# A change to a kernel

A Trainium2 kernel in raw Bass. Each change is traced through the code before it is run; then its result is given, and at the end why.

## The inputs

From the reference program:

~~~python
kernel_name = 'mk_decoder_preln_d1_seqx_r8_1f55f2'
~~~

The reference program's inputs, by name, type and shape:

~~~text
x: float32 [4, 256, 256]
ctx_512: float32 [4, 1601, 64]
L0_attn_wq: float32 [2048, 256]
L0_attn_wk: float32 [512, 256]
L0_attn_wv: float32 [512, 256]
L0_attn_wo: float32 [256, 2048]
L0_xattn_Wq: float32 [256, 256]
L0_xattn_Wkv_expand: float32 [512, 64]
L0_xattn_Wout: float32 [256, 256]
L0_ffn_w_gate: float32 [256, 1024]
L0_ffn_w_up: float32 [256, 1024]
L0_ffn_w_down: float32 [1024, 256]
~~~

## The kernel

This version passes the check below. Parts that the changes do not touch are left out, as marked.

~~~python
from contextlib import ExitStack
import numpy as np
import concourse.bass as bass
from concourse import mybir
ALU = mybir.AluOpType
# ... lines 6 to 11 stand in the diff
KT = D // P
TT = S // P
H, KV, HD = 32, 8, 64
R = H // KV
HALF = HD // 2
WIN = 32
QB = 32
NQB = S // QB
WK = QB + WIN
PAIRS = KV // 2
GROUPS = KV // 4
QG = GROUPS * R
RG = QG + GROUPS
XH, XD, L = 16, 16, 64
HG = XH * XD // P
# ... lines 27 to 32 stand in the diff
EPS = 1e-5
# ... lines 34 to 47 stand in the diff
        n = NEXT_USES.index(name)
        return n % NM, n // NM
    last = isinstance(b, int) and b == B - 1
    n = (LAST_USES if last else USES).index(name)
    before = len([m for m in range(len(NEXT_USES)) if m % NM == n % NM])
    per = len([m for m in range(len(USES)) if m % NM == n % NM])
# ... lines 54 to 57 left out
def build(nc, x, ctxT, wqk, wv, wo, xwq, xwk, xwv, xwo, wgu, wd, trig, masks, ident, rowmask, out):
    es = ExitStack()
    with es:
        def sb(name, shape, dt=F32):
            return es.enter_context(nc.sbuf_tensor(name, shape, dt))
        def sem(name):
            return es.enter_context(nc.semaphore(name))
        wqk_sb = sb("wqk_sb", [P, KT, RG, 2, P])
        wv_sb = sb("wv_sb", [P, KT, KV * HD])
        wo_sb = sb("wo_sb", [P, PAIRS, R, D])
        xwq_sb = sb("xwq_sb", [P, KT, D])
# ... lines 69 to 75 stand in the diff
        mask_f = sb("mask_f", [P, 2 * WK + P])
        ident_sb = sb("ident_sb", [P, P])
# ... lines 78 to 95 stand in the diff
        total = sb("total", [P, ND, 8])
        inv = sb("inv", [P, ND, 8])
        pT = sb("pT", [P, 2, 512])
        ctx_sb = sb("ctx_sb", [L, S])
        k2T = sb("k2T", [P, HG, S])
        k2d = sb("k2d", [P, HG, HPT, S])
# ... lines 102 to 110 stand in the diff
        s_ident = sem("s_ident")
        s_trig = sem("s_trig")
        s_masks = sem("s_masks")
# ... lines 114 to 121 stand in the diff
        s_zero = sem("s_zero")
        s_cbf = sem("s_cbf")
# ... lines 124 to 127 left out
        s_var = sem("s_var")
        s_rstd = sem("s_rstd")
# ... lines 130 to 135 stand in the diff
        s_exp = sem("s_exp")
        s_sum = sem("s_sum")
        s_inv = sem("s_inv")
        s_norm = sem("s_norm")
# ... lines 140 to 146 left out
        s_mag = sem("s_mag")
        s_beats = sem("s_beats")
# ... lines 149 to 152 left out
        def bank(name, b):
            k, _ = ring_use(name, b)
            return ps[:, BANK_M + k, :]
        def half_banks(name, b):
            return bank(name, b).rearrange("p (t n) -> p t n", t=2)
        def wait_filled(eng, name, b):
            k, n = ring_use(name, b)
            eng.wait_ge(s_filled[k], n + 1)
# ... lines 161 to 172 stand in the diff
            def load_x(b):
                return x[b].rearrange("(t p) d -> p t d", p=P)
            sp.dma_start(x_ln[:], load_x(0)).then_inc(s_xln, 16)
            sp.dma_start(ident_sb[:], ident).then_inc(s_ident, 16)
            for g in (QG, QG + 1):
                sp.dma_start(wqk_sb[:, :, g], wqk[:, :, g]).then_inc(s_wk, 16)
            sp.dma_start(trig_sb[:], trig).then_inc(s_trig, 16)
            sp.dma_start(wv_sb[:], wv).then_inc(s_wv, 16)
            for g in range(0, QG, 2):
                sp.dma_start(wqk_sb[:, :, g:g + 2], wqk[:, :, g:g + 2]).then_inc(s_wq, 16)
            sp.dma_start(mask_f[:], masks).then_inc(s_masks, 16)
            sp.dma_start(rowmask_sb[:], rowmask).then_inc(s_masks, 16)
            sp.dma_start(xwk_sb[:], xwk).then_inc(s_xw, 16)
            sp.dma_start(xwv_sb[:], xwv).then_inc(s_xw, 16)
            sp.dma_start(ctx_sb[:], ctxT[0]).then_inc(s_ctx, 16)
            sp.dma_start(x_res[:], load_x(0)).then_inc(s_xres, 16)
# ... lines 189 to 201 stand in the diff
                if b + 1 < B:
                    sp.wait_ge(s_out, 16 * (b + 1))
                    sp.dma_start(x_res[:], load_x(b + 1)).then_inc(s_xres, 16)
            sp.wait_ge(s_out, 16 * B)
        @block.tensor
        def _(pe):
            def claim(name, b):
# ... lines 209 to 221 stand in the diff
                claim(name, b)
                o = half_banks(name, b)
                for half in range(2):
                    for k in range(KT):
                        mm = pe.matmul(o[:, half, :], wqk_sb[:, k, g, half, :], xnT[:, 0, k, :],
                                       start=(k == 0), stop=(k == KT - 1))
                mm.then_inc(filled(name, b), 1)
            def v_tile(name, b, t):
                claim(name, b)
                for k in range(KT):
                    mm = pe.matmul(bank(name, b), xnT[:, 0, k, t * P:(t + 1) * P], wv_sb[:, k, :],
                                   start=(k == 0), stop=(k == KT - 1))
                mm.then_inc(filled(name, b), 1)
            def unit_scores(b, i):
# ... lines 236 to 255 left out
                else:
# ... lines 257 to 268 left out
                    mm = pe.matmul(o, q2T[:, h0 // HPT, tile * P:(tile + 1) * P],
                                   k2d[:, h0 // HPT, h0 % HPT:h0 % HPT + n, 0:(tile + 1) * P],
                                   start=False, stop=True, skip_group_check=True)
                mm.then_inc(s_score, 1)
            def unit_transpose(b, i):
                u = UNITS * b + i
                pe.wait_ge(s_norm, u + 1)
                if not (isinstance(b, int) and u < 2):
                    pe.wait_ge(s_pT, u - 1)
                for c in range(4):
                    mm = pe.transpose(ps[:, BANK_PT + i % 2, c * P:(c + 1) * P],
                                      prob[:, i % ND, c * P:(c + 1) * P], ident_sb[:])
                mm.then_inc(s_tr, 1)
            def unit_values(b, i):
                u = UNITS * b + i
                pe.wait_ge(s_pT, u + 1)
# ... lines 285 to 292 stand in the diff
                        pe.wait_ge(s_oT, NQB * b + i)
                    for p in range(PAIRS):
                        mm = pe.matmul(ps[:, BANK_O, p * P:(p + 1) * P], vb[:, i, p, :], pT_i[:, p, :],
                                       start=True, stop=True)
# ... lines 297 to 303 stand in the diff
                    for pair in range(2 - tile):
                        quad = (h0 + 2 * pair) % HPT // 2
                        o = ps[32 * quad:32 * quad + 32, BANK_O, :].rearrange("p (g s) -> p g s", g=HG)
                        n = 0
                        for h in range(2):
                            for kt in range(tile + 1):
                                c = (2 * pair + h) if tile == 0 else 2 * h + kt
                                mm = pe.matmul(o[:, h0 // HPT, tile * P:(tile + 1) * P],
# ... lines 312 to 314 left out
                mm.then_inc(s_av, 1)
            def window_out(b, t):
                if t == 0:
                    claim("wo", b)
                pe.wait_ge(s_oT, NQB * b + NQB // TT * (t + 1))
                n = 0
                for p in range(PAIRS):
                    for r in range(R):
                        mm = pe.matmul(half_banks("wo", b)[:, t, :], qs[:, p, t * P:(t + 1) * P, r],
                                       wo_sb[:, p, r, :], start=(n == 0), stop=(n == H // 2 - 1))
# ... lines 325 to 332 stand in the diff
                                   start=True, stop=True)
                mm.then_inc(filled("xk", b), 1)
                claim("xv", b)
                for t in range(TT):
                    mm = pe.matmul(half_banks("xv", b)[:, t, :], ctx_sb[:, t * P:(t + 1) * P], xwv_sb[:],
                                   start=True, stop=True)
                mm.then_inc(filled("xv", b), 1)
            def cross_q(b):
                claim("xq", b)
                wait_drained(pe, "ln2", b)
                for g in range(HG):
                    for k in range(KT):
                        mm = pe.matmul(half_banks("xq", b)[:, g, :], xwq_sb[:, k, g * P:(g + 1) * P],
                                       xnT[:, 1, k, :], start=(k == 0), stop=(k == KT - 1))
                mm.then_inc(filled("xq", b), 1)
            def cross_out(b):
                claim("out", b)
                pe.wait_ge(s_o2T, b + 1)
                for t in range(TT):
                    for g in range(HG):
                        mm = pe.matmul(half_banks("out", b)[:, t, :], o2T[:, g, t * P:(t + 1) * P],
                                       xwo_sb[:, g, :], start=(g == 0), stop=(g == HG - 1))
                mm.then_inc(filled("out", b), 1)
            def gate_up(b, c, j):
                for w, name in enumerate(("gate", "up")):
# ... lines 358 to 366 stand in the diff
                    claim("down", b)
                for j in range(4):
                    pe.wait_ge(s_kept, 4 * (FC * b + c) + j + 1)
                    for t in range(TT):
                        mm = pe.matmul(half_banks("down", b)[:, t, :], hidden[:, c, j, t * P:(t + 1) * P],
                                       wd_sb[:, c * 4 + j, :], start=(c == 0 and t == 0 and j == 0),
                                       stop=(c == FC - 1 and j == 3), skip_group_check=True)
                if c == FC - 1:
                    mm.then_inc(filled("down", b), 1)
            def batch(b, more):
# ... lines 377 to 386 stand in the diff
                        wait_drained(pe, "ln1", b)
                        rope_group("k0", b, QG)
                    if i == 9:
# ... lines 390 to 407 stand in the diff
                    if LAG_T <= i < XU + LAG_T:
                        unit_transpose(b, NQB + i - LAG_T)
                    if i in X_FILL and more:
# ... lines 411 to 431 stand in the diff
            rope_group("k1", None, QG + 1)
            pe.wait_ge(s_wv, 16)
            v_tile("v0", None, 0)
            v_tile("v1", None, 1)
            pe.wait_ge(s_wq, 16 * (QG // 2))
            for g in range(QG):
                rope_group(f"q{g}", None, g)
            pe.wait_ge(s_cbf, 2)
# ... lines 440 to 452 stand in the diff
                dve.wait_ge(s_stats, n)
                for t in range(TT):
                    ins = dve.bn_aggr(moments[:, which, t, :], stats[:, which, t, :])
                ins.then_inc(s_mom, 1)
                dve.wait_ge(s_mom, n)
# ... lines 458 to 465 stand in the diff
                wait_filled(dve, name, b)
                if n > 2:
                    dve.wait_ge(s_addP, pool_sums(n - 2))
# ... lines 469 to 477 stand in the diff
                cos, sin = rope[:, ring, 0], rope[:, ring, 1]
                if g < QG:
                    G, r = g // R, g % R
                    for up in range(2):
                        rows = slice(64 * up, 64 * up + 64)
                        ins = dve.tensor_tensor(qs[64:128, 2 * G + up, :, r], cos[rows, 1, :], sin[rows, 0, :],
                                                ALU.add)
                else:
                    G = g - QG
                    for i in range(4):
                        rows = slice(32 * i, 32 * i + 32)
                        to = 64 + 32 * (i % 2)
                        ins = dve.tensor_tensor(kd[to:to + 32, 2 * G + i // 2, i % 2, WIN:], cos[rows, 1, :],
                                                sin[rows, 0, :], ALU.add)
                ins.then_inc(s_addV, 1)
            def unit_shape(i):
                return dict(g=8 if i < NQB else (4 if i - NQB < XU0 else 2))
            def unit_max(b, i):
# ... lines 496 to 499 left out
                if i >= NQB:
                    dve.tensor_reduce(mx[:, i % ND, 0:g], src, AX.X, ALU.max, negate=True).then_inc(s_max, 1)
                    return
                dve.tensor_reduce(mx[:, i % ND, 0:g], src, AX.X, ALU.max).then_inc(s_max, 1)
# ... lines 504 to 506 left out
                dve.tensor_tensor(prob[:, i % ND, :].rearrange("p (g k) -> p g k", g=g), src,
                                  mx[:, i % ND, 0:g].unsqueeze(2).broadcast_to([P, g, 512 // g]),
                                  ALU.subtract).then_inc(s_sub, 1)
            def unit_sum(b, i):
# ... lines 511 to 517 left out
                    dve.wait_ge(s_sum, NQB * b + i + 1)
# ... lines 519 to 526 stand in the diff
            def chunk_values(b, c, j):
                wait_filled(dve, f"up{c}{j}", b)
                wait_drained(dve, f"gate{c}{j}", b)
                h = hidden[:, c, 2 * j:2 * j + 2, :]
                dve.tensor_tensor(h, h, half_banks(f"up{c}{j}", b), ALU.mult)\
                   .then_inc(drained(f"up{c}{j}", b), 1)
            def sparsify(b, c):
                n = FC * b + c + 1
                dve.wait_ge(s_mag, n)
                dve.tensor_tensor(beats[:, 0:2, :], mag[:, 0::2, :], mag[:, 1::2, :], ALU.is_ge)
                dve.tensor_tensor(beats[:, 2:4, :], mag[:, 0:2, :], mag[:, 2:4, :], ALU.is_ge)
                dve.tensor_tensor(beats[:, 4, :], mag[:, 0, :], mag[:, 3, :], ALU.is_ge)
                dve.tensor_tensor(beats[:, 5, :], mag[:, 1, :], mag[:, 2, :], ALU.is_ge).then_inc(s_beats, 1)
                dve.wait_ge(s_beats, n)
                b01, b23, b02, b13, b03, b12 = (beats[:, k, :] for k in range(6))
                dve.tensor_tensor(part[:, 0:2, :], beats[:, 2:4, :], beats[:, 4:6, :], ALU.add)
                dve.tensor_tensor(part[:, 2, :], b02, b12, ALU.add)
                dve.tensor_tensor(part[:, 3, :], b13, b03, ALU.add).then_inc(s_part, 1)
                dve.wait_ge(s_part, n)
                dve.tensor_tensor(wins[:, 0, :], part[:, 0, :], b01, ALU.add)
                dve.tensor_tensor(wins[:, 1, :], part[:, 1, :], b01, ALU.subtract)
                dve.tensor_tensor(wins[:, 2, :], b23, part[:, 2, :], ALU.subtract)
                dve.tensor_tensor(wins[:, 3, :], part[:, 3, :], b23, ALU.add).then_inc(s_wins, 1)
                dve.wait_ge(s_wins, n)
                for j, (op, least) in enumerate(((ALU.is_ge, 2.0), (ALU.is_ge, 1.0), (ALU.is_ge, 0.0),
                                                 (ALU.is_le, 1.0))):
                    dve.scalar_tensor_tensor(hidden[:, c, j, :], wins[:, j, :], least, hidden[:, c, j, :],
                                             op, ALU.mult).then_inc(s_kept, 1)
            def add_out(b):
                wait_filled(dve, "down", b)
                dve.tensor_tensor(x_res[:], half_banks("down", b), x_res[:], ALU.add)\
                   .then_inc(drained("down", b), 1)
            def next_group(name, b, g, k):
                n = RG * (b + 1) + k
# ... lines 561 to 574 stand in the diff
                        next_group("k0", b, QG, 1)
                    if i == 10 and more:
                        next_group("k1", b, QG + 1, 2)
                wait_filled(dve, "wo", b)
                dve.wait_ge(s_xres, 16 * (b + 1))
# ... lines 580 to 586 stand in the diff
                for i in range(XU + LAG_V):
                    if i < XU:
                        unit_max(b, NQB + i)
                    if 1 <= i <= XU:
# ... lines 591 to 610 stand in the diff
            layer_norm(x_ln, 0, 1)
# ... lines 612 to 616 left out
            for g in range(GROUPS):
                rope_group(f"k{g}", None, QG + g, g + 1)
                rope_sums(f"k{g}", None, QG + g, g + 1)
# ... lines 620 to 625 stand in the diff
                batch(b, b + 1 < B)
        @block.gpsimd
        def _(pool):
            def inverse_root(which, n):
                pool.wait_ge(s_var, n)
                pool.tensor_tensor(rstd[:, which, :], vareps[:, which, :], power[:], ALU.pow).then_inc(s_rstd, 1)
            def rope_sums(name, b, g, n):
                wait_drained(pool, name, b)
                ring = (n - 1) % 2
                cos, sin = rope[:, ring, 0], rope[:, ring, 1]
                done = pool_sums(n - 1)
                if g < QG:
                    G, r = g // R, g % R
                    for up in range(2):
                        if done + up:
                            pool.wait_ge(s_addP, done + up)
                        rows = slice(64 * up, 64 * up + 64)
                        pool.tensor_tensor(qs[0:64, 2 * G + up, :, r], cos[rows, 0, :], sin[rows, 1, :],
                                           ALU.subtract).then_inc(s_addP, 1)
                else:
                    G = g - QG
                    for i in range(4):
                        if done + i:
                            pool.wait_ge(s_addP, done + i)
                        rows = slice(32 * i, 32 * i + 32)
                        to = 32 * (i % 2)
                        pool.tensor_tensor(kd[to:to + 32, 2 * G + i // 2, i % 2, WIN:], cos[rows, 0, :],
                                           sin[rows, 1, :], ALU.subtract).then_inc(s_addP, 1)
            def unit_norm(b, i):
# ... lines 655 to 658 left out
                pool.tensor_tensor(p, p, inv[:, i % ND, 0:g].unsqueeze(2).broadcast_to([P, g, 512 // g]),
                                   ALU.mult).then_inc(s_norm, 1)
            def next_group(name, b, g, k):
                rope_sums(name, b, g, RG * (b + 1) + k)
            def after_sums(b, k):
                pool.wait_ge(s_addP, pool_sums(RG) * (b + 1) + pool_sums(k))
            def batch(b, more):
                after_sums(b, 0)
                for i in range(NQB):
                    if i == 1 and more:
                        inverse_root(0, 3 * b + 2)
                    unit_norm(b, i)
                if more:
                    pool.wait_ge(s_norm, UNITS * b + NQB)
                    next_group("k0", b, QG, 1)
                    next_group("k1", b, QG + 1, 2)
                    after_sums(b, 2)
                inverse_root(1, 3 * b + (3 if more else 2))
# ... lines 677 to 681 left out
                for i in range(XU + LAG_V):
                    if 1 <= i <= XU:
                        unit_norm(b, NQB + i - 1)
                    if i in X_FILL and more:
                        pool.wait_ge(s_norm, UNITS * b + NQB + min(i, XU))
                        g = X_FILL[i]
                        next_group(f"q{g}", b, g, 3 + g)
                        after_sums(b, 3 + g)
                inverse_root(2, 3 * b + (4 if more else 3))
                if more:
                    pool.wait_ge(s_rstd, 3 * b + 4)
                    for g in range(5, QG):
                        next_group(f"q{g}", b, g, 3 + g)
# ... lines 695 to 697 left out
            pool.memset(vb[:], 0.0).then_inc(s_zero, 1)
# ... lines 699 to 706 left out
        def _(act):
            def copy_norm(name, b, which):
# ... lines 709 to 727 stand in the diff
                    act.wait_ge(s_sub, NQB * b + i + 1)
                    act.activation(prob[:, i % ND, :], prob[:, i % ND, :], ACT.Exp, scale=HD ** -0.5)\
                       .then_inc(s_exp, 1)
                    return
                act.wait_ge(s_max, u + 1)
                act.wait_ge(s_tr, u - ND + 1)
                g = 4 if i - NQB < XU0 else 2
                k = 512 // g
                for h in range(g):
                    ins = act.activation(prob[:, i % ND, h * k:(h + 1) * k],
                                         ps[:, BANK_S + i % 2, h * k:(h + 1) * k], ACT.Exp,
                                         bias=mx[:, i % ND, h:h + 1], accum_out=total[:, i % ND, h:h + 1])
                ins.then_inc(s_exp, 1)
            def unit_pT(b, i):
                u = UNITS * b + i
                act.wait_ge(s_tr, u + 1)
                if not (isinstance(b, int) and u < 2):
                    act.wait_ge(s_av, u - 1)
                act.activation(pT[:, i % 2, :], ps[:, BANK_PT + i % 2, :], ACT.Copy).then_inc(s_pT, 1)
            def unit_out(b, i):
                act.wait_ge(s_av, UNITS * b + i + 1)
                act.activation(qs_rows[:, :, i * P:(i + 1) * P],
# ... lines 750 to 757 stand in the diff
                    for t in range(TT):
                        ins = act.activation(v2z[:, t, e::2, e * XD:(e + 1) * XD], src[:, t, :, e, :], ACT.Copy)
# ... lines 760 to 815 stand in the diff
def constants():
    inv_freq = (1.0 / np.float32(10000.0) ** (np.arange(0, HD, 2, dtype=np.float32) / np.float32(HD)))
    angle = np.arange(S, dtype=np.float32)[:, None] * inv_freq.astype(np.float32)[None, :]
    cos, sin = np.cos(angle).T, np.sin(angle).T
    trig = np.tile(np.stack([cos, sin], axis=1), (4, 1, 1)).astype(np.float32)
    q, k = np.arange(QB)[:, None], np.arange(WK)[None, :]
    hidden = (k > WIN + q) | (k < q)
    first = hidden | (k < WIN)
# ... lines 824 to 827 left out
    return trig, masks, np.eye(P, dtype=np.float32), rowmask
# ... lines 829 to 861 left out
~~~

## The check

Each version is built for the chip and then run in the instruction-level simulator with its race detector on. The run must end, and the outputs must be finite and agree with the reference within bounds. A version can fail by a data race, a semaphore race, a deadlock, NaN or inf, wrong values, a read of memory that it has not written, or a refusal by the build. The simulator fills memory that was never written with NaN and refuses most reads of bytes that still belong to an earlier tile.

## Change 1, to the kernel above

~~~diff
--- before.py
+++ after.py
@@ -6,6 +6,7 @@
 ACT = mybir.ActivationFunctionType
 AX = mybir.AxisListType
 F32 = mybir.dt.float32
+F32R = mybir.dt.float32r
 BF16 = mybir.dt.bfloat16
 P = 128
 B, S, D = 4, 256, 256
@@ -27,6 +28,8 @@
 HPT = P // XD
 XU0, XU1 = 4, 8
 XU = XU0 + XU1
+WCHUNKS = 4
+SPLIT_AT = {3: 0, 4: 1, 8: 2, 9: 3}
 UNITS = NQB + XU
 FF = 1024
 FC = FF // (4 * P)
@@ -34,14 +37,13 @@
 MASKED = -1.0e37
 LAG_T, LAG_V = 3, 4
 ND = 4
-X_FILL = {1: 2, 12: 3, 13: 4}
+X_FILL = {1: 2, 13: 3}
 BANK_S, BANK_PT, BANK_O, BANK_M = 0, 2, 4, 5
 NM = 3
-NEXT_USES = ["ln1", "k0", "k1", "v0", "v1"] + [f"q{g}" for g in range(QG)]
-USES = (["xk", "xv", "ln1", "k0", "wo", "k1", "v0", "v1", "q0", "ln2", "xq", "q1", "q2", "q3", "q4",
-         "out", "q5", "q6", "ln3"]
-        + [f"{w}{c}{j}" for c in range(FC) for j in range(2) for w in ("gate", "up")]
-        + ["q7", "down"])
+NEXT_USES = ["ln1", "k0", "k1", "v0", "v1"] + [f"q{g}" for g in range(QG)] + ["xk", "xv"]
+USES = (["ln1", "k0", "wo", "k1", "v0", "v1", "q0", "q1", "ln2", "xq", "q2", "q3", "q4",
+         "out", "q5", "q6", "ln3", "gate00", "up00", "gate01", "up01", "q7", "gate10", "up10",
+         "gate11", "up11", "down", "xk", "xv"])
 LAST_USES = [u for u in USES if u not in NEXT_USES]
 def ring_use(name, b):
     if b is None:
@@ -69,7 +71,8 @@
         xwk_sb = sb("xwk_sb", [L, D])
         xwv_sb = sb("xwv_sb", [L, D])
         xwo_sb = sb("xwo_sb", [P, HG, D])
-        wgu_sb = sb("wgu_sb", [P, KT, 2, FC * 4, P])
+        wgu_hi = sb("wgu_hi", [P, KT, 2, FC * 4, P], F32R)
+        wgu_lo = sb("wgu_lo", [P, KT, 2, FC * 4, P], F32R)
         wd_sb = sb("wd_sb", [P, FC * 4, D])
         trig_sb = sb("trig_sb", [P, 2, S])
         mask_sb = sb("mask_sb", [P, 2 * WK + P], BF16)
@@ -78,18 +81,23 @@
         ident_bf = sb("ident_bf", [P, P], BF16)
         rowmask_sb = sb("rowmask_sb", [P, HPT])
         power = sb("power", [P, TT])
+        wcols = KT * 2 * FC * 4 * P // WCHUNKS
+        raw = sb("raw", [P, 2, wcols])
         x_ln = sb("x_ln", [P, TT, D])
         x_res = sb("x_res", [P, TT, D])
         stats = sb("stats", [P, 3, TT, 6])
         moments = sb("moments", [P, 3, TT, 2])
         vareps = sb("vareps", [P, 3, TT])
         rstd = sb("rstd", [P, 3, TT])
-        xn = sb("xn", [P, 3, TT, D])
-        xnT = sb("xnT", [P, 3, KT, S])
+        xn = sb("xn", [P, TT, D])
+        xnT = sb("xnT", [P, 2, KT, S])
+        x3_hi = sb("x3_hi", [P, KT, S], F32R)
+        x3_lo = sb("x3_lo", [P, KT, S], F32R)
         rope = sb("rope", [P, 2, 2, 2, S])
         qs = sb("qs", [P, PAIRS, S, R])
         qs_rows = qs[:].rearrange("p c s r -> p c (s r)")
         kd = sb("kd", [P, PAIRS, 2, WIN + S])
+        v_sb = sb("v_sb", [P, TT, KV * HD])
         vb = sb("vb", [P, NQB, PAIRS, 2 * HD])
         prob = sb("prob", [P, ND, 512])
         mx = sb("mx", [P, ND, 8])
@@ -102,9 +110,10 @@
         v2z = sb("v2z", [P, TT, XH, 2 * XD])
         q2T = sb("q2T", [P, HG, S])
         o2T = sb("o2T", [P, HG, S])
-        hidden = sb("hidden", [P, FC, 4, S])
-        mag = sb("mag", [P, 4, S])
-        beats = sb("beats", [P, 6, S], BF16)
+        work = k2d[:].rearrange("p g h s -> p (g h) s")
+        hidden = work[:, 0:4 * FC, :].rearrange("p (c j) s -> p c j s", c=FC)
+        mag = work[:, 4 * FC:4 * FC + 4, :]
+        beats = work[:, 4 * FC + 4:4 * FC + 7, :].bitcast(BF16).rearrange("p a (b s) -> p (a b) s", b=2)
         part = sb("part", [P, 4, S], BF16)
         wins = sb("wins", [P, 4, S], BF16)
         ps = es.enter_context(nc.psum_tensor("ps", [P, 8, 512], F32))
@@ -114,8 +123,8 @@
         s_wk = sem("s_wk")
         s_wq = sem("s_wq")
         s_wv = sem("s_wv")
-        s_wrest = [sem(f"s_w{n}") for n in ("wo", "xattn", "gu", "d")]
-        s_wo, s_xw, s_wgu, s_wd = s_wrest
+        s_wrest = [sem(f"s_w{n}") for n in ("wo", "xattn", "d")]
+        s_wo, s_xw, s_wd = s_wrest
         s_xln = sem("s_xln")
         s_xres = sem("s_xres")
         s_ctx = sem("s_ctx")
@@ -130,6 +139,11 @@
         s_xn = sem("s_xn")
         s_addP = sem("s_addP")
         s_addV = sem("s_addV")
+        s_vb = sem("s_vb")
+        s_x3hi = sem("s_x3hi")
+        s_wraw = [sem(f"s_wraw{k}") for k in range(2)]
+        s_whi = sem("s_whi")
+        s_wlo = sem("s_wlo")
         s_score = sem("s_score")
         s_max = sem("s_max")
         s_sub = sem("s_sub")
@@ -161,12 +175,16 @@
         def wait_drained(eng, name, b):
             k, n = ring_use(name, b)
             eng.wait_ge(s_drained[k], n + 1)
-        def wait_before(eng, name, b):
-            wait_drained(eng, name, b - 1 if not isinstance(b, int) or b else None)
+        def before(b):
+            return b - 1 if not isinstance(b, int) or b else None
         def filled(name, b):
             return s_filled[ring_use(name, b)[0]]
         def drained(name, b):
             return s_drained[ring_use(name, b)[0]]
+        flat = lambda w: w.rearrange("p k w c n -> p (k w c n)")
+        wgu_c = [flat(wgu)[:, c * wcols:(c + 1) * wcols] for c in range(WCHUNKS)]
+        hi_c = [flat(wgu_hi[:])[:, c * wcols:(c + 1) * wcols] for c in range(WCHUNKS)]
+        lo_c = [flat(wgu_lo[:])[:, c * wcols:(c + 1) * wcols] for c in range(WCHUNKS)]
         block = es.enter_context(nc.Block())
         @block.sync
         def _(sp):
@@ -189,13 +207,16 @@
             sp.dma_start(wo_sb[:], wo).then_inc(s_wo, 16)
             sp.dma_start(xwq_sb[:], xwq).then_inc(s_xw, 16)
             sp.dma_start(xwo_sb[:], xwo).then_inc(s_xw, 16)
-            sp.dma_start(wgu_sb[:], wgu).then_inc(s_wgu, 16)
+            for c in range(WCHUNKS):
+                if c >= 2:
+                    sp.wait_ge(s_wlo, c - 1)
+                sp.dma_start(raw[:, c % 2, :], wgu_c[c]).then_inc(s_wraw[c % 2], 16)
             sp.dma_start(wd_sb[:], wd).then_inc(s_wd, 16)
             for b in range(B):
                 if b + 1 < B:
                     sp.wait_ge(s_xn, 3 * b - 1 if b else 1)
                     sp.dma_start(x_ln[:], load_x(b + 1)).then_inc(s_xln, 16)
-                    wait_filled(sp, "xv", b)
+                    wait_filled(sp, "xv", before(b))
                     sp.dma_start(ctx_sb[:], ctxT[b + 1]).then_inc(s_ctx, 16)
                 wait_drained(sp, "down", b)
                 sp.dma_start(out[b].rearrange("(t p) d -> p t d", p=P), x_res[:]).then_inc(s_out, 16)
@@ -209,13 +230,13 @@
                 k, n = ring_use(name, b)
                 if not (isinstance(n, int) and n == 0):
                     pe.wait_ge(s_drained[k], n)
-            def transpose_norm(name, b, which, n):
+            def transpose_norm(name, b, n):
                 claim(name, b)
                 pe.wait_ge(s_xn, n)
                 o = half_banks(name, b)
                 for k in range(KT):
                     for t in range(TT):
-                        mm = pe.transpose(o[:, k, t * P:(t + 1) * P], xn[:, which, t, k * P:(k + 1) * P],
+                        mm = pe.transpose(o[:, k, t * P:(t + 1) * P], xn[:, t, k * P:(k + 1) * P],
                                           ident_sb[:])
                 mm.then_inc(filled(name, b), 1)
             def rope_group(name, b, g):
@@ -285,8 +306,7 @@
                 pT_i = pT[:, i % 2, :].rearrange("p (c n) -> p c n", c=4)
                 if i < NQB:
                     if i == 0:
-                        wait_before(pe, "v0", b)
-                        wait_before(pe, "v1", b)
+                        pe.wait_ge(s_vb, b + 1)
                         if not (isinstance(b, int) and b == 0):
                             pe.wait_ge(s_o2T, b)
                     else:
@@ -297,7 +317,7 @@
                 else:
                     j = i - NQB
                     if j == 0:
-                        wait_drained(pe, "xv", b)
+                        wait_drained(pe, "xv", before(b))
                         pe.wait_ge(s_oT, NQB * (b + 1))
                     tile = 0 if j < XU0 else 1
                     h0 = j * 4 if tile == 0 else (j - XU0) * 2
@@ -325,8 +345,8 @@
                         n += 1
                 if t == TT - 1:
                     mm.then_inc(filled("wo", b), 1)
-            def latent_kv(b):
-                pe.wait_ge(s_ctx, 16 * (b + 1))
+            def latent_kv(b, n):
+                pe.wait_ge(s_ctx, 16 * n)
                 claim("xk", b)
                 for g in range(HG):
                     mm = pe.matmul(half_banks("xk", b)[:, g, :], xwk_sb[:, g * P:(g + 1) * P], ctx_sb[:],
@@ -358,9 +378,12 @@
                     use = f"{name}{c}{j}"
                     claim(use, b)
                     for m in range(2):
-                        for k in range(KT):
-                            mm = pe.matmul(half_banks(use, b)[:, m, :], wgu_sb[:, k, w, c * 4 + 2 * j + m, :],
-                                           xnT[:, 2, k, :], start=(k == 0), stop=(k == KT - 1))
+                        at = c * 4 + 2 * j + m
+                        parts = [(wp[:, k, w, at, :], xp[:, k, :]) for k in range(KT)
+                                 for wp, xp in ((wgu_hi, x3_hi), (wgu_lo, x3_hi), (wgu_hi, x3_lo))]
+                        for n, (wp, xp) in enumerate(parts):
+                            mm = pe.matmul(half_banks(use, b)[:, m, :], wp, xp, start=(n == 0),
+                                           stop=(n == len(parts) - 1))
                     mm.then_inc(filled(use, b), 1)
             def down(b, c):
                 if c == 0:
@@ -377,10 +400,8 @@
                 for i in range(NQB + LAG_V):
                     if i < NQB:
                         unit_scores(b, i)
-                    if i == 1:
-                        latent_kv(b)
-                    if i == 4 and more:
-                        transpose_norm("ln1", b, 0, 3 * b + 2)
+                    if i == 2 and more:
+                        transpose_norm("ln1", b, 3 * b + 2)
                     if LAG_T <= i < NQB + LAG_T:
                         unit_transpose(b, i - LAG_T)
                     if i == 8 and more:
@@ -390,18 +411,17 @@
                         window_out(b, 0)
                     if i == 10 and more:
                         rope_group("k1", b, QG + 1)
-                    if i == 11 and more:
-                        v_tile("v0", b, 0)
                     if i >= LAG_V:
                         unit_values(b, i - LAG_V)
+                if more:
+                    v_tile("v0", b, 0)
                 window_out(b, 1)
                 if more:
                     v_tile("v1", b, 1)
                     rope_group("q0", b, 0)
-                transpose_norm("ln2", b, 1, 3 * b + (3 if more else 2))
+                    rope_group("q1", b, 1)
+                transpose_norm("ln2", b, 3 * b + (3 if more else 2))
                 cross_q(b)
-                if more:
-                    rope_group("q1", b, 1)
                 for i in range(XU + LAG_V):
                     if i < XU:
                         unit_scores(b, NQB + i)
@@ -411,21 +431,28 @@
                         rope_group(f"q{X_FILL[i]}", b, X_FILL[i])
                     if i >= LAG_V:
                         unit_values(b, NQB + i - LAG_V)
+                if more:
+                    rope_group("q4", b, 4)
                 cross_out(b)
                 if more:
                     rope_group("q5", b, 5)
                     rope_group("q6", b, 6)
-                transpose_norm("ln3", b, 2, 3 * b + (4 if more else 3))
+                transpose_norm("ln3", b, 3 * b + (4 if more else 3))
+                if isinstance(b, int) and b == 0:
+                    pe.wait_ge(s_wlo, WCHUNKS)
                 wait_drained(pe, "ln3", b)
-                for c in range(FC):
-                    for j in range(2):
-                        gate_up(b, c, j)
+                for j in range(2):
+                    gate_up(b, 0, j)
                 if more:
                     rope_group("q7", b, 7)
-                for c in range(FC):
-                    down(b, c)
+                for j in range(2):
+                    gate_up(b, 1, j)
+                down(b, 0)
+                if more:
+                    latent_kv(b, b + 2)
+                down(b, 1)
             pe.wait_ge(s_ident, 16)
-            transpose_norm("ln1", None, 0, 1)
+            transpose_norm("ln1", None, 1)
             wait_drained(pe, "ln1", None)
             pe.wait_ge(s_wk, 16 * GROUPS)
             rope_group("k0", None, QG)
@@ -440,13 +467,13 @@
             pe.wait_ge(s_zero, 3)
             pe.wait_ge(s_wo, 16)
             pe.wait_ge(s_xw, 16 * 4)
-            pe.wait_ge(s_wgu, 16)
+            latent_kv(None, 1)
             pe.wait_ge(s_wd, 16)
             for b in range(B):
                 batch(b, b + 1 < B)
         @block.vector
         def _(dve):
-            def layer_norm(src, which, n):
+            def layer_norm(src, which, n, prior=None):
                 for t in range(TT):
                     ins = dve.bn_stats(stats[:, which, t, :], src[:, t, :])
                 ins.then_inc(s_stats, 1)
@@ -458,8 +485,10 @@
                 dve.tensor_scalar(vareps[:, which, :], moments[:, which, :, 1], EPS, None,
                                   ALU.add).then_inc(s_var, 1)
                 dve.wait_ge(s_rstd, n)
+                if prior:
+                    wait_filled(dve, *prior)
                 for t in range(TT):
-                    ins = dve.tensor_scalar(xn[:, which, t, :], src[:, t, :], moments[:, which, t, 0:1],
+                    ins = dve.tensor_scalar(xn[:, t, :], src[:, t, :], moments[:, which, t, 0:1],
                                             rstd[:, which, t:t + 1], ALU.subtract, ALU.mult)
                 ins.then_inc(s_xn, 1)
             def rope_group(name, b, g, n):
@@ -469,9 +498,9 @@
                 src = half_banks(name, b)
                 ring = (n - 1) % 2
                 cos, sin = rope[:, ring, 0], rope[:, ring, 1]
-                dve.tensor_tensor(cos, src, trig_sb[:, 0:1, :].broadcast_to([P, 2, S]), ALU.mult)
-                dve.tensor_tensor(sin, src, trig_sb[:, 1:2, :].broadcast_to([P, 2, S]), ALU.mult)\
-                   .then_inc(drained(name, b), 1)
+                for by, to in enumerate((cos, sin)):
+                    ins = dve.tensor_tensor(to, src, trig_sb[:, by:by + 1, :].broadcast_to([P, 2, S]), ALU.mult)
+                ins.then_inc(drained(name, b), 1)
             def rope_sums(name, b, g, n):
                 wait_drained(dve, name, b)
                 ring = (n - 1) % 2
@@ -519,8 +548,20 @@
                 if not (isinstance(b, int) and u < ND):
                     dve.wait_ge(s_norm, u - ND + 1)
                 dve.reciprocal(inv[:, i % ND, 0:g], total[:, i % ND, 0:g]).then_inc(s_inv, 1)
+            def v_blocks(b, q):
+                if q % (P // QB) == 0:
+                    wait_drained(dve, f"v{q // (P // QB)}", b)
+                rows = slice(q % (P // QB) * QB, q % (P // QB) * QB + QB)
+                src = v_sb[rows, q // (P // QB), :].rearrange("p (c e d) -> p c e d", c=PAIRS, e=2)
+                for e in range(2):
+                    for own in range(2 if q + 1 < NQB else 1):
+                        u = q + own
+                        to = 64 * e + WIN * (1 - own)
+                        ins = dve.tensor_copy(vb[to:to + QB, u, :, e * HD:(e + 1) * HD], src[:, :, e, :])
+                if q == NQB - 1:
+                    ins.then_inc(s_vb, 1)
             def cross_keys(b):
-                wait_drained(dve, "xk", b)
+                wait_drained(dve, "xk", before(b))
                 for h in range(HPT):
                     ins = dve.tensor_scalar(k2d[:, 1, h, :], k2T[:, 1, :], rowmask_sb[:, h:h + 1], None, ALU.mult)
                 ins.then_inc(s_k2v, 1)
@@ -561,14 +602,15 @@
                 rope_group(name, b, g, n)
                 rope_sums(name, b, g, n)
             def batch(b, more):
+                first = isinstance(b, int) and b == 0
                 for i in range(NQB + LAG_V):
                     if i < NQB:
                         unit_max(b, i)
                     if 1 <= i <= NQB:
                         unit_sum(b, i - 1)
-                    if i == 1 and more:
+                    if i == 0 and more:
                         dve.wait_ge(s_xln, 16 * (b + 2))
-                        layer_norm(x_ln, 0, 3 * b + 2)
+                        layer_norm(x_ln, 0, 3 * b + 2, ("ln1", None) if first else ("ln3", b - 1))
                     if i == 5:
                         cross_keys(b)
                     if i == 9 and more:
@@ -580,7 +622,7 @@
                 dve.tensor_tensor(x_res[:], half_banks("wo", b), x_res[:], ALU.add)\
                    .then_inc(drained("wo", b), 1)
                 wait_drained(dve, "wo", b)
-                layer_norm(x_res, 1, 3 * b + (3 if more else 2))
+                layer_norm(x_res, 1, 3 * b + (3 if more else 2), ("ln1", b) if more else ("ln3", b - 1))
                 if more:
                     next_group("q0", b, 0, 3)
                     next_group("q1", b, 1, 4)
@@ -591,20 +633,34 @@
                         unit_sum(b, NQB + i - 1)
                     if i in X_FILL and more:
                         next_group(f"q{X_FILL[i]}", b, X_FILL[i], 3 + X_FILL[i])
+                    if 3 <= i < 3 + NQB and more:
+                        v_blocks(b, i - 3)
+                    if i in SPLIT_AT and first:
+                        c = SPLIT_AT[i]
+                        dve.wait_ge(s_whi, c + 1)
+                        dve.tensor_tensor(lo_c[c], raw[:, c % 2, :], hi_c[c].bitcast(F32), ALU.subtract)\
+                           .then_inc(s_wlo, 1)
+                if more:
+                    next_group("q4", b, 4, 7)
                 wait_filled(dve, "out", b)
                 dve.tensor_tensor(x_res[:], half_banks("out", b), x_res[:], ALU.add)\
                    .then_inc(drained("out", b), 1)
                 wait_drained(dve, "out", b)
-                layer_norm(x_res, 2, 3 * b + (4 if more else 3))
+                layer_norm(x_res, 2, 3 * b + (4 if more else 3), ("ln2", b))
+                dve.wait_ge(s_x3hi, b + 1)
+                dve.tensor_tensor(x3_lo[:], half_banks("ln3", b), x3_hi[:].bitcast(F32), ALU.subtract)\
+                   .then_inc(drained("ln3", b), 1)
                 if more:
                     next_group("q5", b, 5, 8)
                     next_group("q6", b, 6, 9)
-                for c in range(FC):
-                    for j in range(2):
-                        chunk_values(b, c, j)
-                    sparsify(b, c)
+                for j in range(2):
+                    chunk_values(b, 0, j)
                 if more:
                     next_group("q7", b, 7, 10)
+                sparsify(b, 0)
+                for j in range(2):
+                    chunk_values(b, 1, j)
+                sparsify(b, 1)
                 add_out(b)
             dve.memset(power[:], -0.5).then_inc(s_zero, 1)
             dve.wait_ge(s_xln, 16)
@@ -620,6 +676,7 @@
             for g in range(QG):
                 rope_group(f"q{g}", None, g, GROUPS + g + 1)
                 rope_sums(f"q{g}", None, g, GROUPS + g + 1)
+                v_blocks(None, g)
             dve.wait_ge(s_masks, 32)
             dve.tensor_copy(mask_sb[:], mask_f[:]).then_inc(s_cbf, 1)
             for b in range(B):
@@ -709,19 +766,9 @@
                 wait_filled(act, name, b)
                 act.activation(xnT[:, which], half_banks(name, b), ACT.Copy)\
                    .then_inc(drained(name, b), 1)
-            def v_blocks(name, b, t):
+            def v_copy(name, b, t):
                 wait_filled(act, name, b)
-                src = bank(name, b).rearrange("p (c e d) -> p c e d", c=PAIRS, e=2)
-                for q in range(P // QB):
-                    u = P // QB * t + q
-                    for e in range(2):
-                        for own in range(2):
-                            if u + 1 - own >= NQB:
-                                continue
-                            to = 64 * e + WIN * own
-                            ins = act.activation(vb[to:to + QB, u + 1 - own, :, e * HD:(e + 1) * HD],
-                                                 src[q * QB:(q + 1) * QB, :, e, :], ACT.Copy)
-                ins.then_inc(drained(name, b), 1)
+                act.activation(v_sb[:, t, :], bank(name, b), ACT.Copy).then_inc(drained(name, b), 1)
             def unit_exp(b, i):
                 u = UNITS * b + i
                 if i < NQB:
@@ -750,8 +797,7 @@
                                ps[:, BANK_O, :].rearrange("p (c n) -> p c n", c=PAIRS), ACT.Copy).then_inc(s_oT, 1)
             def latent_kv(b):
                 wait_filled(act, "xk", b)
-                act.activation(k2T[:], half_banks("xk", b), ACT.Copy)\
-                   .then_inc(drained("xk", b), 1)
+                act.activation(k2T[:], half_banks("xk", b), ACT.Copy).then_inc(drained("xk", b), 1)
                 wait_filled(act, "xv", b)
                 src = half_banks("xv", b).rearrange("p t (h e d) -> p t h e d", h=XH // 2, e=2)
                 for e in range(2):
@@ -760,56 +806,67 @@
                 ins.then_inc(drained("xv", b), 1)
             def cross_keys(b, h):
                 if h == 0:
-                    wait_drained(act, "xk", b)
+                    wait_drained(act, "xk", before(b))
                 ins = act.activation(k2d[:, 0, h, :], k2T[:, 0, :], ACT.Copy, scale=rowmask_sb[:, h:h + 1])
                 if h == HPT - 1:
                     ins.then_inc(s_k2a, 1)
+            def gate(b, c, j):
+                use = f"gate{c}{j}"
+                wait_filled(act, use, b)
+                act.activation(hidden[:, c, 2 * j:2 * j + 2, :], half_banks(use, b), ACT.Silu)\
+                   .then_inc(drained(use, b), 1)
+            def magnitudes(b, c):
+                wait_drained(act, f"up{c}1", b)
+                if c:
+                    act.wait_ge(s_beats, FC * b + c)
+                act.activation(mag, hidden[:, c], ACT.Abs).then_inc(s_mag, 1)
             def batch(b, more):
                 for i in range(NQB + LAG_V):
-                    if i < NQB:
-                        unit_exp(b, i)
-                    if i == 2:
-                        latent_kv(b)
-                    if i == 4 and more:
-                        copy_norm("ln1", b, 0)
                     if LAG_T <= i < NQB + LAG_T:
                         unit_pT(b, i - LAG_T)
                     if i >= LAG_V:
                         unit_out(b, i - LAG_V)
+                    if i < NQB:
+                        unit_exp(b, i)
+                    if i == 2 and more:
+                        copy_norm("ln1", b, 0)
                     if 3 <= i < 3 + HPT:
                         cross_keys(b, i - 3)
                 if more:
-                    v_blocks("v0", b, 0)
-                    v_blocks("v1", b, 1)
+                    v_copy("v0", b, 0)
+                    v_copy("v1", b, 1)
                 copy_norm("ln2", b, 1)
                 wait_filled(act, "xq", b)
                 act.activation(q2T[:], half_banks("xq", b), ACT.Copy, scale=XD ** -0.5)\
                    .then_inc(drained("xq", b), 1)
                 for i in range(XU + LAG_T):
+                    if i >= LAG_T:
+                        unit_pT(b, NQB + i - LAG_T)
                     if i < XU:
                         unit_exp(b, NQB + i)
-                    if i >= LAG_T:
-                        unit_pT(b, NQB + i - LAG_T)
+                    if i in SPLIT_AT and isinstance(b, int) and b == 0:
+                        c = SPLIT_AT[i]
+                        act.wait_ge(s_wraw[c % 2], 16 * (c // 2 + 1))
+                        act.activation(hi_c[c], raw[:, c % 2, :], ACT.Copy).then_inc(s_whi, 1)
                 act.wait_ge(s_av, UNITS * (b + 1))
                 act.activation(o2T[:], ps[:, BANK_O, :].rearrange("p (g s) -> p g s", g=HG), ACT.Copy)\
                    .then_inc(s_o2T, 1)
-                copy_norm("ln3", b, 2)
-                for c in range(FC):
-                    for j in range(2):
-                        use = f"gate{c}{j}"
-                        wait_filled(act, use, b)
-                        if not (isinstance(b, int) and b == 0):
-                            wait_filled(act, "down", b - 1)
-                        act.activation(hidden[:, c, 2 * j:2 * j + 2, :], half_banks(use, b), ACT.Silu)\
-                   .then_inc(drained(use, b), 1)
-                    wait_drained(act, f"up{c}1", b)
-                    if c or not (isinstance(b, int) and b == 0):
-                        act.wait_ge(s_beats, FC * b + c)
-                    act.activation(mag[:], hidden[:, c], ACT.Abs).then_inc(s_mag, 1)
+                wait_filled(act, "ln3", b)
+                act.activation(x3_hi[:], half_banks("ln3", b), ACT.Copy).then_inc(s_x3hi, 1)
+                for j in range(2):
+                    gate(b, 0, j)
+                magnitudes(b, 0)
+                for j in range(2):
+                    gate(b, 1, j)
+                magnitudes(b, 1)
+                if more:
+                    latent_kv(b)
+                    wait_filled(act, "down", b)
             copy_norm("ln1", None, 0)
+            v_copy("v0", None, 0)
+            v_copy("v1", None, 1)
             act.wait_ge(s_zero, 3)
-            v_blocks("v0", None, 0)
-            v_blocks("v1", None, 1)
+            latent_kv(None)
             act.wait_ge(s_masks, 32)
             for b in range(B):
                 batch(b, b + 1 < B)
~~~

### Trace

1. The hunks in order.
   - Constants: F32R, WCHUNKS and SPLIT_AT are new. X_FILL drops from `{1: 2, 12: 3, 13: 4}` to `{1: 2, 13: 3}`. USES is reordered, with xk/xv moved to the end, and NEXT_USES gets xk/xv at its end.
   - Buffers: wgu_hi, wgu_lo, raw, x3_hi, x3_lo and v_sb are added; xn and xnT shrink; hidden, mag and beats become views of k2d.
   - Semaphores: s_wgu goes; s_vb, s_x3hi, s_wraw, s_whi and s_wlo arrive.
   - SP: wgu loads in four chunks, and the ctx load waits on xv of `before(b)`.
   - PE: latent_kv moves to the end of the previous batch, q1 and q4 move, and gate_up makes three products per k.
   - DVE: layer_norm gets `prior`; v_blocks moves here from ACT; the lo split is new; q4 goes after the cross loop; the feed-forward part is reordered.
   - ACT: v_copy, gate, magnitudes and the hi split.
   - The gpsimd block has no hunk.

2. Ring order. USES has 29 entries: ln1 0, k0 1, wo 2, k1 3, v0 4, v1 5, q0 6, q1 7, ln2 8, xq 9, q2 10, q3 11, q4 12, out 13, q5 14, q6 15, ln3 16, the gates, ups and q7 from 17 to 25, down 26, xk 27, xv 28. PE claims ln1 at i=2, k0 at i=8, wo, k1 at i=10, then v0, v1, q0, q1, ln2, xq, q2, q3, q4, out, q5, q6, ln3, gate00..up01, q7, gate10..up11, down, xk, xv. That is the list order. down sits in ring slot 2, xk in 0 and xv in 1, so latent_kv between the two halves of down touches other banks. This closes.

3. k2d aliasing. k2d has 2*8 = 16 rows of S. hidden takes rows 0-7, mag 8-11, and beats 12-14 (three fp32 rows are six bf16 rows). Could gate overwrite k2d while cross scores still read it? ACT first runs `act.wait_ge(s_av, UNITS * (b + 1))`, after every score of the batch. Could cross_keys of b+1 overwrite hidden while down reads it? ACT ends the batch with `wait_filled(act, "down", b)`, and DVE ends in add_out, which waits for the same fill. Both close. The removed s_beats wait for c=0 is covered by that same fill, since down waits on s_kept.

4. latent_kv. The prologue call waits for s_ctx 16; batch 0 calls `latent_kv(b, b + 2)`, which waits for 32. SP issues ctx[1] after xv of None is filled, so ctx_sb is not overwritten early. k2T and v2z are rewritten by ACT after the s_av wait for the batch. Closed.

5. Weight split. Chunk c lands in raw[c % 2]; SP waits for s_wlo >= c-1 at c=2 and c=3. ACT waits for s_wraw[c % 2] at 16*(c//2+1), and DVE waits for s_whi c+1. PE waits for s_wlo 4 before gate_up in batch 0. The chain closes. x3_lo is written after s_x3hi, and its drained increment gates PE.

6. v_blocks now runs on DVE in the prologue, while vb is zeroed by `pool.memset(vb[:], 0.0)`. The former writer, ACT, had `act.wait_ge(s_zero, 3)` before it. No s_zero wait is printed on DVE before `v_blocks(None, g)`; the q0 group with n=3 waits for `s_addP`, from Pool work placed after that memset if the left-out Pool lines keep that order. Lines 612-616 and 699-706 decide it and are left out, so this stays only possible.

7. Which engines walk X_FILL? PE, DVE and Pool all do. For PE the dropped q4 returns as `rope_group("q4", b, 4)` after the loop; for DVE as `next_group("q4", b, 4, 7)`. Does Pool get a matching call? The Pool batch, printed without a gap from the cross loop onward, runs `if i in X_FILL and more:` with g = X_FILL[i], now 2 at i=1 and 3 at i=13. After the loop come `inverse_root(2, ...)`, a wait on s_rstd, and `for g in range(5, QG): next_group(f"q{g}", b, g, 3 + g)`, which is g = 5, 6, 7. Neither place contains 4.

8. Could left-out Pool lines 677-681 hold q4? They lie before the loop and are unchanged. In the passing version the loop itself did q4 at i=13 with n index 7, after q3 with index 6, so a q4 call there would have been a second one. The gap can account only for q0 and q1. Pool therefore skips q4 in every batch with `more`, batch 0 included.

9. The count. GROUPS = 2, QG = 8, RG = 10. A k group makes 4 increments of s_addP and a q group 2, so pool_sums(10) = 2*4 + 8*2 = 24. In batch 0 Pool adds k0, k1 (8) and q0..q3 (8): s_addP = 24 + 16 = 40. For q5, n = 10 + 8 = 18, so done = pool_sums(17) = 24 + 8 + 5*2 = 42. rope_sums then runs `pool.wait_ge(s_addP, done + up)` with done = 42 at up = 0. The increments printed for s_addP are all in Pool's own rope_sums; q4's two never come, so 40 stays below 42.

10. Who is held? Before that wait Pool has done inverse_root(2), so ln3 can be normalised. DVE does q4 (n=17), waiting for pool_sums(15) = 24 + 8 + 3*2 = 38, which passes. For q5 (n=18) it needs pool_sums(16) = 40, met. For q6 (n=19) it needs pool_sums(17) = 42, never met. DVE stops there, so chunk_values, sparsify and add_out of batch 0 do not run. PE stops at down on s_kept or earlier on a claim, and SP waits on the down drain. The halt is complete and does not depend on timing.

11. Remaining places. xn is single-buffered; each `prior` names the PE transpose that last read it (ln1 of None, ln3 of b-1, ln1 of b, ln2 of b), so it closes. The F32R operands are written by ACT Copy and DVE subtract, and the subtracts read the hi parts through a bitcast to F32; nothing printed settles a refusal.

12. Weighing. The missing q4 on Pool is certain in batch 0 on every schedule: the wait for 42 against a count of 40 hangs. The vb zeroing order is only possible and rests on unseen lines. The forecast is a hang.

Verdict before the run: it deadlocks (chance of passing: 3 in 100).

### Result

The version was refused by the build.

~~~text
AssertionError: ran out of SBUF while allocating tensor wins (dt.bfloat16[128, 4, 256]); need 2048B, have 896B (base=228448, top=229344)
  line 916, in kernel: build(nc, **args)
  line 118, in build: wins = sb("wins", [P, 4, S], BF16)
  line 64, in sb: return es.enter_context(nc.sbuf_tensor(name, shape, dt))
~~~

## Trying a fix

The message says `wins` needs 2048 bytes per partition and 896 remain, so 1152 are missing. `raw`, `v_sb`, the doubled `wgu` buffers and the x3 pair outgrow what the change saved. A repair must free those bytes: `part` is the last reader of beats rows 2 to 5, so `wins` can lie there, after `s_part`.

The build hid three halts. SP waits on `s_wlo` before loading `wd` and the next `x_ln`, without which batch 0 never reaches the splits. DVE's `layer_norm` at i=0 awaits `s_rstd`, but Pool runs `inverse_root` at i=1, likely behind `s_inv`, which follows that norm. Step 9 names Pool's missing q4. Each needs its matching place. DVE's prologue `v_blocks` also lost ACT's `s_zero` wait; the order is likely otherwise indirect.

~~~diff
--- before.py
+++ after.py
@@ -116,5 +116,5 @@
         beats = work[:, 4 * FC + 4:4 * FC + 7, :].bitcast(BF16).rearrange("p a (b s) -> p (a b) s", b=2)
         part = sb("part", [P, 4, S], BF16)
-        wins = sb("wins", [P, 4, S], BF16)
+        wins = beats[:, 2:6, :]
         ps = es.enter_context(nc.psum_tensor("ps", [P, 8, 512], F32))
         s_ident = sem("s_ident")
@@ -208,7 +208,5 @@
             sp.dma_start(xwq_sb[:], xwq).then_inc(s_xw, 16)
             sp.dma_start(xwo_sb[:], xwo).then_inc(s_xw, 16)
-            for c in range(WCHUNKS):
-                if c >= 2:
-                    sp.wait_ge(s_wlo, c - 1)
+            for c in range(2):
                 sp.dma_start(raw[:, c % 2, :], wgu_c[c]).then_inc(s_wraw[c % 2], 16)
             sp.dma_start(wd_sb[:], wd).then_inc(s_wd, 16)
@@ -219,4 +217,8 @@
                     wait_filled(sp, "xv", before(b))
                     sp.dma_start(ctx_sb[:], ctxT[b + 1]).then_inc(s_ctx, 16)
+                if b == 0:
+                    for c in range(2, WCHUNKS):
+                        sp.wait_ge(s_wlo, c - 1)
+                        sp.dma_start(raw[:, c % 2, :], wgu_c[c]).then_inc(s_wraw[c % 2], 16)
                 wait_drained(sp, "down", b)
                 sp.dma_start(out[b].rearrange("(t p) d -> p t d", p=P), x_res[:]).then_inc(s_out, 16)
@@ -674,4 +676,5 @@
                 rope_group(f"k{g}", None, QG + g, g + 1)
                 rope_sums(f"k{g}", None, QG + g, g + 1)
+            dve.wait_ge(s_zero, 3)
             for g in range(QG):
                 rope_group(f"q{g}", None, g, GROUPS + g + 1)
@@ -723,5 +726,5 @@
                 after_sums(b, 0)
                 for i in range(NQB):
-                    if i == 1 and more:
+                    if i == 0 and more:
                         inverse_root(0, 3 * b + 2)
                     unit_norm(b, i)
@@ -745,4 +748,7 @@
                         next_group(f"q{g}", b, g, 3 + g)
                         after_sums(b, 3 + g)
+                if more:
+                    next_group("q4", b, 4, 7)
+                    after_sums(b, 7)
                 inverse_root(2, 3 * b + (4 if more else 3))
                 if more:
~~~

Dropping the allocation of 2048 bytes leaves 896 free. The next chunk's beats come after `s_mag`, which follows later DVE work, so the reads of `wins` are over. SP now serves batch 0 before it waits for the splits, Pool's root comes before its first norm, and q4 lifts `s_addP` from 40 to 42. The risks are the F32R operands, the views that share `k2d` with the cross keys, and the unseen source of the third `s_zero` count. Chance of passing: 66 in 100.

The patched version passed the check.

The run confirms that the patched version builds and passes; it was not run on a chip. The patch cures the shortage and keeps the split. No hunk was tested alone. Moving Pool's `inverse_root(0, ...)` and adding DVE's `s_zero` wait rest on guesses at left-out lines, and that wait may be more order than needed. It gives up a separate `wins`; `o2T = q2T` would also free 2048 bytes.

## Why change 1 failed

The SBUF page of the Trainium skill gives 224 KiB active less 16 KiB of scratch, 212992 bytes. The printed declarations sum to 213912 with `wins`, and to 202648 before the change, which fitted. The total with `wins` is 920 bytes over. The message asks for 1152, because its base stands 200 bytes above the sum without `wins` plus the scratch, and its top stands 32 bytes below 224 KiB. For the halts the rule is that an engine's queue runs in order: a wait may not stand before work that its own release needs. Before the change `wgu` needed no staging buffer, and PE, DVE and Pool all walked q4 in `X_FILL`.

On a chip. The build refuses this version, so no program exists and nothing reaches a chip.

The trace in hindsight. No step formed the space total. Step 1 listed the new buffers and went on, although every tensor's shape is printed.

Steps 7 to 9 found a real second fault, hidden by the refusal: Pool never does q4. The patched version adds the call. The hang itself was not run.

Step 5's "The chain closes" is false. DVE, at i=0 of batch 0, needs `dve.wait_ge(s_xln, 16 * (b + 2))`, which is loaded inside SP's batch loop, and PE needs `s_wd` in its prologue. Both stand behind SP's wait for a split that comes later in batch 0. That cycle (not run) comes before q4, so step 10's progress to q5 is wrong too, as is step 12's ranking of q4 as the stop.

No step saw that DVE's `layer_norm(x_ln, 0, ...)` moved from i=1 to i=0, ahead of `unit_sum(b, 0)`, while Pool's matching root stayed at i=1. The wait in `unit_norm` is on left-out lines, so this is a likely further cycle (not run).

Step 6's worry over zeroing `vb` stays open on the printed lines: the patched version adds `dve.wait_ge(s_zero, 3)`, so its run does not test the prologue without it.

To carry over. When a change adds or enlarges SBUF tensors, add up every SBUF declaration in bytes per partition against 224 KiB less the 16 KiB scratch. A total only a few hundred bytes under that limit may still be refused, as the 232 further bytes in this message show.
